# A change to a kernel

A Trainium2 kernel in raw Bass. Each change is traced through the code before it is run; then its result is given, and at the end why.

## The inputs

The reference program's inputs, by name, type and shape:

~~~text
x: float32 [2, 1024, 256]
ctx_1024: float32 [2, 77, 256]
mask_BxS2_bk0: bool [2, 77]
g_xattn: float32 [1]
g_ffn: float32 [1]
L0_xattn_W: float32 [256, 256]
L0_xattn_b: float32 [256]
L0_ffn_w_router: float32 [256, 8]
L0_ffn_fc1_w: float32 [8, 256, 512]
L0_ffn_fc2_w: float32 [8, 256, 256]
L0_ffn_gate_w: float32 [256, 512]
L0_ffn_up_w: float32 [256, 512]
L0_ffn_down_w: float32 [512, 256]
~~~

## The kernel

This version passes the check below. Parts that the changes do not touch are left out, as marked.

~~~python
import concourse.bass as bass
from concourse import mybir
from contextlib import ExitStack
F32 = mybir.dt.float32
F32R = mybir.dt.float32r
BF16 = mybir.dt.bfloat16
I32 = mybir.dt.int32
U8 = mybir.dt.uint8
ALU = mybir.AluOpType
ACT = mybir.ActivationFunctionType
X = mybir.AxisListType.X
P = 128
B, S, D = 2, 1024, 256
J = 77
E, I = 8, 256
F = 512
TOK = B * S
NT = TOK // P
TB = S // P
NG = 8
GT = NT // NG
GN = GT * P
K = D // P
FC = F // P
NS = 4
SN = TOK // NS
ST = SN // P
UNITS = NS * FC
REGION = TOK + P
PAD_ROW = E * REGION
ROW = D + 4
N_TILES = (2 * TOK + E * (P - 1)) // P
NOWHERE = 1.0e6
BIG = 1.0e30
EPS = 1e-5
SCH = 6
WCH = 3 * E
CHUNKS = SCH + WCH
SLOTS = 4
LOADS = 8
SMALL = 2 + K + K * E
NH = 2
HT = NT // NH
IN_A = 7
HELD = 3
U0 = UNITS - HELD
MID = tuple(IN_A + 2 * i for i in range(5))
LAST = tuple(range(CHUNKS - 3, CHUNKS))
LATER = {3: 1, 4: 1, 5: 1, 6: 1, 7: 1, 8: 2, 9: 2, 10: 3, 11: 3}
ORDER = list(range(SCH + 8)) + list(range(SCH + 12, CHUNKS)) + list(range(SCH + 8, SCH + 12))
def build(nc, x, ctx_t, ctx_in, mask, small, W_t, chunks, out):
    rows = nc.dram_tensor("rows", [PAD_ROW + P, ROW], F32).ap()
    parts = nc.dram_tensor("parts", [2 * TOK, D], F32).ap()
    x_v = x.rearrange("b (p t) d -> b p t d", t=TB)
    out_v = out.rearrange("b (p t) d -> b p t d", t=TB)
    parts_v = parts.rearrange("(k b p t) d -> k b p t d", k=2, b=B, t=TB)
    with ExitStack() as ctx:
        here = [16640]
        def at_byte(name, shape, dt, byte):
            return nc.alloc_sbuf_tensor_at(name, shape, dt, offset=byte)
        def sb(name, shape, dt=F32):
            n = 1
            for d in shape[1:]:
                n *= d
            n *= 2 if dt is BF16 else 1 if dt is U8 else 4
            h = at_byte(name, shape, dt, here[0])
            here[0] += (n + 31) // 32 * 32
            return h
        def sem(name):
            return ctx.enter_context(nc.semaphore(name))
# ... lines 71 to 78 left out
        hrows_at = here[0]
        hrows = sb("hrows", [P, NT, ROW])
        ht_hi_at = here[0]
        ht_hi = sb("ht_hi", [P, K, TOK], F32R)
# ... lines 83 to 126 left out
        before = sb("before", [P, P], BF16)
# ... lines 128 to 167 left out
        t_w = sb("t_w", [P, N_TILES], I32)
        t_off = sb("t_off", [P, N_TILES], I32)
        t_offf = sb("t_offf", [P, N_TILES])
        dst_tmp = sb("dst_tmp", [P, N_TILES])
        dst = sb("dst", [P, N_TILES], I32)
        w_t = sb("w_t", [P, N_TILES])
        pad_rows = sb("pad_rows", [P, ROW])
        assert here[0] <= 229376, here[0]
        bank = [ctx.enter_context(nc.psum_tensor(f"bank{i}", [P, 512], F32)) for i in range(8)]
        GU = ((bank[0], bank[1]), (bank[2], bank[3]))
        BD = ((bank[4], bank[7]), (bank[5], bank[6]), (bank[4], bank[7]), (bank[5], bank[6]))
        BP = (bank[1], bank[7])
        M_H, M_Y, M_A, M_X = (bank[0], bank[1]), (bank[4], bank[7]), bank[3], bank[2]
        names = """const_i const_c const_r const_m stats1 mean1 var_first pre1 rstd1 xn_first xn_ready yp_ps yp_r tanh_g tg_half mask_b wr_h wr_l
            xt_ps xt_h xt_l wt_h wt_l y_h y_l xp_ps xp sc_ps sc_in sc_max sc_exp eT_ps eT_h eT_l mt_ps s_inv resid stats2 mean2 pre2 pow2 rstd2 h_ready
            hT_ps ht_h ht_l lg_ps lg_read rt picked rank_ps placed wts low_expert w_sign w_tanh fields slots t_expm scattered pads tb tiles_known
            chunk_h chunk_lp chunk_lv gate_ps up_ps sil prod act_h act_l dn_ps dn_added
            xT_ps xT_h xT_l h1_ps m_sil m_prod aT_ps aT_h aT_l y2_ps y_sb dst_t dst_f w_f
            low_added done last_ps outs""".split()
        s = {n: sem(n) for n in names}
        x_in = [sem(f"x_in{g}") for g in range(NG)]
        small_in, wt_in, yT_in, y_in, mask_in = (sem(n) for n in ("small_in", "wt_in", "yT_in", "y_in", "mask_in"))
        chunk_in = [sem(f"chunk_in{i}") for i in range(CHUNKS // 2)]
        tile_in = [sem(f"tile_in{i}") for i in range(LOADS)]
        part_out = [sem(f"part_out{i}") for i in range(SLOTS)]
        low_in = [sem(f"low_in{g}") for g in range(NS)]
        high_in = [sem(f"high_in{g}") for g in range(NS)]
        def after(eng, name, value):
            if not (isinstance(value, int) and value <= 0):
                eng.wait_ge(s[name], value)
        def bc_mid(ap, n):
            return ap.unsqueeze(1).broadcast_to([ap.shape[0], n, ap.shape[1]])
        def bc_last(ap, n):
            return ap.unsqueeze(2).broadcast_to([ap.shape[0], ap.shape[1], n])
        def at(t3, i):
            return t3[:, bass.ds(i, 1), :].rearrange("p a d -> p (a d)")
        def batch_of(g):
            return g // (NG // B)
        def chunk_bufs(i):
            c = ORDER[i]
            raw_, hi_, lo_ = (sw_raw, sw_hi, sw_lo) if c < SCH else (ew_raw, ew_hi, ew_lo)
            c = c if c < SCH else c - SCH
            return raw_[:, c, :], hi_[:, c, :], lo_[:, c, :]
        def by_pool(i):
            return i < IN_A or i in MID + LAST
        def chunks_at(slot_):
            return 1 if 1 <= slot_ <= IN_A else 0
        def cut_lo(eng, i):
            after(eng, "chunk_h", i + 1)
            raw_, hi_, lo_ = chunk_bufs(i)
            eng.tensor_tensor(out=lo_, in0=raw_, in1=hi_.bitcast(F32), op=ALU.subtract)\
                .then_inc(s["chunk_lp" if by_pool(i) else "chunk_lv"], 1)
        block = ctx.enter_context(nc.Block())
        @block.sync
        def _(sp):
            def load_x(g):
                b, t = g // (NG // B), GT * (g % (NG // B))
                sp.dma_start(acc[:, GT * g:GT * g + GT, :], x_v[b, :, t:t + GT, :]).then_inc(x_in[g], 16)
            sp.dma_start(acc[0:P // 2, 0:GT, :], x_v[0, 0:P // 2, 0:GT, :]).then_inc(x_in[0], 16)
            load_x(1)
            sp.dma_start(sm[:], small).then_inc(small_in, 16)
            sp.dma_start(mrow[:], mask).then_inc(mask_in, 16)
            sp.wait_ge(x_in[0], 32)
            for g in range(2, NG):
                load_x(g)
            for i in range(0, CHUNKS, 2):
                c = ORDER[i]
                to = sw_raw[:, c:c + 2, :] if c < SCH else ew_raw[:, c - SCH:c - SCH + 2, :]
                sp.dma_start(to, chunks[c:c + 2].rearrange("c p n -> p c n")).then_inc(chunk_in[i // 2], 16)
            after(sp, "const_r", 6)
            sp.dma_start(rows[PAD_ROW:PAD_ROW + P, :], pad_rows[:]).then_inc(s["pads"], 16)
            after(sp, "tb", 2)
            for e in range(E):
                c = sp.value_load(cnti[0:1, 0, e:e + 1], min_val=0, max_val=TOK)
                sp.dma_start(rows[bass.ds(c + e * REGION, P), :], pad_rows[:]).then_inc(s["pads"], 16)
            after(sp, "pads", 16 * (E + 1))
            after(sp, "scattered", 16 * 2 * NT)
            after(sp, "tiles_known", 3)
            for t in range(N_TILES):
                after(sp, "xT_ps", t - LOADS + 1)
                after(sp, "w_f", t - LOADS + 1)
                off = sp.value_load(t_off[0:1, t:t + 1], min_val=0, max_val=PAD_ROW)
                sp.dma_start(hrows[:, t % LOADS, :], rows[bass.ds(off, P), :]).then_inc(tile_in[t % LOADS], 16)
            for part, landed, buf in ((0, low_in, low_buf), (1, high_in, high_buf)):
                least = (TOK if part == 0 else 2 * TOK) // P // SLOTS
                n = [sp.value_load(turns_n[0:1, part, p:p + 1], min_val=16 * least, max_val=16 * N_TILES)
                     for p in range(SLOTS)]
                for p in range(SLOTS):
                    sp.wait_ge(part_out[p], n[p])
                for g in range(NS):
                    b, t = g // (NS // B), ST * (g % (NS // B))
                    sp.dma_start(buf[:, ST * g:ST * g + ST, :], parts_v[part, b, :, t:t + ST, :])\
                        .then_inc(landed[g], 16)
            for g in range(NS - 1):
                after(sp, "done", g + 1)
                b, t = g // (NS // B), ST * (g % (NS // B))
                sp.dma_start(out_v[b, :, t:t + ST, :], acc[:, ST * g:ST * g + ST, :]).then_inc(s["outs"], 16)
            after(sp, "dn_added", TOK // P)
            sp.dma_start(out_v[B - 1, :, TB - 2:TB, :], acc[:, NT - 2:NT, :]).then_inc(s["outs"], 16)
            for p in range(SLOTS):
                sp.wait_ge(part_out[p], 16 * ((N_TILES + SLOTS - 1 - p) // SLOTS))
            after(sp, "outs", 16 * (NS + 1))
        @block.gpsimd
        def _(pool):
            pool.memset(ident[:], 0.0).then_inc(s["const_i"], 1)
            pool.memset(half[:], -0.5).then_inc(s["const_m"], 1)
            pool.wait_ge(s["const_i"], 1)
            pool.affine_select(out=ident[:], in_=ident[:], compare_op=ALU.not_equal, fill=1.0, base=0,
                               pattern=[[-1, P]], channel_multiplier=1).then_inc(s["const_i"], 1)
            pool.wait_ge(s["const_m"], 1)
            pre = {"1": 0, "2": 0}
# ... lines 279 to 285 left out
            def rstd_first(g0, g1):
                pool.wait_ge(s["mean1"], g1)
                rstd("1", slice(GT * g0, GT * g1), ve1, mv1, nm1, rs1).then_inc(s["rstd1"], g1 - g0)
# ... lines 289 to 304 left out
            pool.memset(ones[:], 1.0).then_inc(s["const_c"], 1)
            norm_first(1)
            rstd_first(2, 3)
            def constants():
                pool.wait_ge(s["const_c"], 1)
                pool.affine_select(out=before[:], in_=ones[:], compare_op=ALU.is_gt, fill=0.0, base=0,
                                   pattern=[[1, P]], channel_multiplier=-1).then_inc(s["const_c"], 1)
                for t_, step_, n_, base_, by_row in ((e_m8, 1, E, -E, 0), (e_reg, REGION, E, 0, 0),
                                                     (tix, 1, N_TILES, 0, 0), (e9, 1, E + 1, 0, 0),
                                                     (down3, -1, SLOTS, SLOTS - 1, 0)):
                    pool.iota(t_[:], pattern=[[step_, n_]], base=base_, channel_multiplier=by_row,
                              allow_small_or_imprecise_dtypes=True).then_inc(s["const_c"], 1)
                pool.iota(hrows[:, :, D].rearrange("p (b t) -> p b t", b=B), pattern=[[S, B], [1, TB]], base=0,
                          channel_multiplier=TB, allow_small_or_imprecise_dtypes=True).then_inc(s["const_r"], 1)
                pool.memset(pad_rows[:, 0:D], 0.0).then_inc(s["const_r"], 1)
                pool.memset(pad_rows[:, D:D + 1], NOWHERE).then_inc(s["const_r"], 1)
                pool.memset(pad_rows[:, D + 1:ROW], 0.0).then_inc(s["const_r"], 3)
            def weight_fields(h):
                sl = slice(HT * h, HT * h + HT)
                after(pool, "tg_half", 2)
                after(pool, "w_tanh", h + 1)
                pool.tensor_scalar(hrows[:, sl, D + 2], wsm[:, 3, sl], tgh[:, 0:1], tgh[:, 0:1], ALU.mult, ALU.add)\
                    .then_inc(s["fields"], 1)
                pool.tensor_scalar(hrows[:, sl, D + 3], wsm[:, 3, sl], tgh[:, 1:2], None, ALU.mult)\
                    .then_inc(s["fields"], 1)
            def scatter(h, n0, n1):
                if n0 == 0:
                    after(pool, "h_ready", HT * (h + 1))
                    after(pool, "fields", 2 * (h + 1))
                    after(pool, "low_expert", h + 1)
                    after(pool, "const_r", 6)
                    after(pool, "slots", h + 1)
                for n in range(n0, n1):
                    k, i = n % 2, n // 2
                    pool.indirect_dma_start(
                        out=rows, out_offset=bass.IndirectOffsetOnAxis(ap=slot[:, h, k, i:i + 1], axis=0),
                        in_=hrows[:, HT * h + i, :], in_offset=None, bounds_check=PAD_ROW - 1, oob_is_err=False,
                    ).then_inc(s["scattered"], 16)
            done = 0
# ... lines 344 to 384 left out
        def _(a):
# ... lines 386 to 389 left out
            def hi(out_, in_, name):
                return a.activation(out_, in_, ACT.Identity).then_inc(s[name], 1)
            def cut_hi(i):
                a.wait_ge(chunk_in[i // 2], 16)
                if i == IN_A:
                    after(a, "mt_ps", NG)
                if i == CHUNKS - 4:
                    after(a, "tiles_known", 3)
                hi(chunk_bufs(i)[1], chunk_bufs(i)[0], "chunk_h")
# ... lines 399 to 403 left out
            def cut_context():
                a.wait_ge(y_in, 16)
                after(a, "tanh_g", 1)
                a.activation(y_hi[:], y_raw[:], ACT.Identity, scale=tg[0:J, 0:1]).then_inc(s["y_h"], 1)
            def context_relu():
                after(a, "yp_ps", 1)
                for o in range(K):
                    a.activation(yp[:, o, :], bank[5][:, o * B * J:(o + 1) * B * J], ACT.Relu, bias=bcol[:, o:o + 1])\
                        .then_inc(s["yp_r"], 1)
            def copy_xt(g):
                after(a, "xt_ps", g + 1)
                after(a, "xp_ps", K * (g - 1))
                hi(xt_hi[g % 2][:].rearrange("p k n -> p (k n)"), bank[0][:], "xt_h")
            def project_relu(g):
                after(a, "sc_ps", g - 1)
                for o in range(K):
                    after(a, "xp_ps", K * g + o + 1)
                    a.activation(xp[g % 2][:, o, :], BP[o][:, 0:GN], ACT.Relu, bias=bcol[:, o:o + 1])\
                        .then_inc(s["xp"], 1)
            def softmax_exp(g):
                after(a, "sc_max", g + 1)
                for j in range(GT):
                    i = GT * g + j
                    a.activation(s_in[g % 2][:, j, :], s_in[g % 2][:, j, :], ACT.Exp, bias=s_max[:, i:i + 1],
                                 accum_out=s_sum[:, i:i + 1]).then_inc(s["sc_exp"], 1)
            def copy_eT(g):
                after(a, "eT_ps", g + 1)
                after(a, "mt_ps", g - 1)
                hi(eT_hi[g % 2][:], bank[3][0:J, 0:GN], "eT_h")
            def norm_second(g):
                after(a, "rstd2", g + 1)
                for j in range(GT):
                    i = GT * g + j
                    a.activation(hrows[:, i, 0:D], acc[:, i, :], ACT.Identity, bias=nb2[:, i:i + 1],
                                 scale=rs2[:, i:i + 1]).then_inc(s["h_ready"], 1)
            def turn_h(g):
                after(a, "hT_ps", g + 1)
                hi(ht_hi[:, :, g * GN:(g + 1) * GN], bank[5][:].rearrange("p (k n) -> p k n", k=K), "ht_h")
            def silu(n):
                after(a, "gate_ps", n + 1)
                after(a, "act_l", n - 1)
                a.activation(act[:, n % 2, :], GU[n % 2][0][:], ACT.Silu).then_inc(s["sil"], 1)
            def silu_hi(n):
                after(a, "prod", n + 1)
                after(a, "dn_ps", n - 1)
                hi(act_hi[:, n % 2, :], act[:, n % 2, :], "act_h")
            def weight_tanh(h):
                sl = slice(HT * h, HT * h + HT)
                after(a, "wts", 3 * (h + 1))
                a.activation(wsm[:, 3, sl], wsm[:, 2, sl], ACT.Tanh).then_inc(s["w_tanh"], 1)
            done = 0
            copy_xt(0)
            context_relu()
            cut_context()
            for t in range(NG):
                if t > 4:
                    norm_second(t - 3)
                if t == 4:
                    turn_h(0)
                if 0 <= t - 1:
                    softmax_exp(t - 1)
                project_relu(t)
                if t == 4:
                    norm_second(1)
                if t <= 3:
                    copy_xt(t + 1)
                if 0 <= t - 1:
                    copy_eT(t - 1)
                if t == 3:
                    norm_second(0)
                if 4 <= t < NG - 1:
                    copy_xt(t + 1)
                if 0 <= t - 4:
                    turn_h(t - 3)
                for i in range(done, done + chunks_at(t)):
                    cut_hi(i)
                done += chunks_at(t)
            norm_second(NG - 3)
            turn_h(NG - 3)
            softmax_exp(NG - 1)
            copy_eT(NG - 1)
            weight_tanh(0)
            silu(0)
            norm_second(NG - 2)
            silu(1)
            silu_hi(0)
            turn_h(NG - 2)
            silu_hi(1)
            norm_second(NG - 1)
            silu(2)
            turn_h(NG - 1)
            silu_hi(2)
            i = IN_A
            for n in range(3, U0 - 1):
                if n == 5:
                    weight_tanh(1)
                silu(n)
                more = 3 if n < 8 else 2
                for j in range(i, i + more):
                    cut_hi(j)
                i += more
                silu_hi(n)
            def m_x(t, p):
                after(a, "xT_ps", t + 1)
                after(a, "h1_ps", t - 1)
                hi(m_xt_hi[:, p, :], M_X[:, 0:D], "xT_h")
            def m_silu(t, p):
                after(a, "h1_ps", t + 1)
                after(a, "aT_ps", t - 1)
                a.activation(act[:, p, 0:I], M_H[p][:, 0:I], ACT.Silu).then_inc(s["m_sil"], 1)
            def m_a(t, p):
                after(a, "aT_ps", t + 1)
                after(a, "y2_ps", t - 1)
                hi(act_hi[:, p, 0:I], M_A[:, 0:I], "aT_h")
            def m_y(t, p):
                after(a, "y2_ps", t + 1)
                after(a, "w_f", t + 1)
                if t >= SLOTS:
                    a.wait_ge(part_out[t % SLOTS], 16 * (t // SLOTS))
                a.activation(y_out[:, t % SLOTS, :], M_Y[p][:, 0:D], ACT.Identity, scale=w_t[:, t:t + 1])\
                    .then_inc(s["y_sb"], 1)
            silu(U0 - 1)
# ... lines 526 to 550 left out
            after(a, "dn_added", TOK // P - 2)
            a.dma_start(out_v[B - 1, :, TB - ST:TB - 2, :], acc[:, NT - ST:NT - 2, :]).then_inc(s["outs"], 16)
        @block.vector
        def _(v):
            TT, TS, STT = v.tensor_tensor, v.tensor_scalar, v.scalar_tensor_tensor
            def lo(out_, in_, hi_, name):
                return TT(out_, in_, hi_.bitcast(F32), ALU.subtract).then_inc(s[name], 1)
            def stats_first(g):
                v.wait_ge(x_in[g], 16 if g else 32)
                for j in range(GT):
                    v.bn_stats(st1[:, GT * g + j, :], acc[:, GT * g + j, :]).then_inc(s["stats1"], 1)
                v.wait_ge(s["stats1"], GT * g + GT)
                for j in range(GT):
                    ins = v.bn_aggr(mv1[:, GT * g + j, :], st1[:, GT * g + j, :])
                ins.then_inc(s["mean1"], 1)
            def softmax_in(g):
                after(v, "sc_ps", g + 1)
                after(v, "eT_ps", g - 1)
                TT(s_in[g % 2][:], bank[2][:, 0:GT * J].rearrange("p (t j) -> p t j", t=GT),
                   bc_mid(mbias[:, batch_of(g), :], GT), ALU.add).then_inc(s["sc_in"], 1)
                after(v, "sc_in", g + 1)
                v.tensor_reduce(s_max[:, GT * g:GT * g + GT], s_in[g % 2][:], X, ALU.max, negate=True)\
                    .then_inc(s["sc_max"], 1)
            def softmax_out(g):
                sl = slice(GT * g, GT * g + GT)
                after(v, "sc_exp", GT * (g + 1))
                v.reciprocal(s_inv[:, sl], s_sum[:, sl]).then_inc(s["s_inv"], 1)
            def residual(g):
                after(v, "mt_ps", g + 1)
                after(v, "s_inv", g + 1)
                for j in range(GT):
                    i = GT * g + j
                    STT(out=acc[:, i, :], in0=bank[4][:, j * D:j * D + D], scalar=s_inv[:, i:i + 1], in1=acc[:, i, :],
                        op0=ALU.mult, op1=ALU.add).then_inc(s["resid"], 1)
            def stats_second(g):
                for j in range(GT):
                    after(v, "resid", GT * g + j + 1)
                    v.bn_stats(st2[:, GT * g + j, :], acc[:, GT * g + j, :]).then_inc(s["stats2"], 1)
                after(v, "stats2", GT * g + GT)
                for j in range(GT):
                    ins = v.bn_aggr(mv2[:, GT * g + j, :], st2[:, GT * g + j, :])
                ins.then_inc(s["mean2"], 1)
            def turn_x(g):
                after(v, "xt_h", g + 1)
                lo(xt_lo[g % 2][:].rearrange("p k n -> p (k n)"), bank[0][:],
                   xt_hi[g % 2][:].rearrange("p k n -> p (k n)"), "xt_l")
            def turn_e(g):
                after(v, "eT_h", g + 1)
                lo(eT_lo[g % 2][:], bank[3][0:J, 0:GN], eT_hi[g % 2][:], "eT_l")
            def turn_h(g):
                after(v, "ht_h", g + 1)
                sl = slice(g * GN, (g + 1) * GN)
                lo(ht_lo[:, :, sl], bank[5][:].rearrange("p (k n) -> p k n", k=K), ht_hi[:, :, sl], "ht_l")
            def product(n):
                after(v, "sil", n + 1)
                after(v, "up_ps", n + 1)
                TT(act[:, n % 2, :], act[:, n % 2, :], GU[n % 2][1][:], ALU.mult).then_inc(s["prod"], 1)
            def product_lo(n):
                after(v, "act_h", n + 1)
                after(v, "dn_ps", n - 1)
                lo(act_lo[:, n % 2, :], act[:, n % 2, :], act_hi[:, n % 2, :], "act_l")
# ... lines 612 to 659 left out
            def second_choice(h):
                sl = slice(HT * h, HT * h + HT)
                then(STT(out=lg[:], in0=oh[:, 0], scalar=-BIG, in1=lg[:], op0=ALU.mult, op1=ALU.add))
                top(h, 1)
                TT(pick[:, sl, :], oh[:, 0], oh[:, 1], ALU.add).then_inc(s["picked"], 1)
            def weigh(h):
                sl = slice(HT * h, HT * h + HT)
                after(v, "picked", h + 1)
                TT(wsm[:, 0, sl], idx[:, 0, sl], idx[:, 1, sl], ALU.is_lt).then_inc(s["wts"], 1)
                TT(wsm[:, 1, sl], mx[:, 0, sl], mx[:, 1, sl], ALU.subtract).then_inc(s["wts"], 1)
                TT(hrows[:, sl, D + 1], idx[:, 0, sl], idx[:, 1, sl], ALU.min).then_inc(s["low_expert"], 1)
                after(v, "wts", 3 * h + 2)
                STT(out=wsm[:, 2, sl], in0=wsm[:, 0, sl], scalar=-0.5, in1=wsm[:, 1, sl], op0=ALU.add, op1=ALU.mult)\
                    .then_inc(s["wts"], 1)
            def slots(h, ps):
                after(v, "rank_ps", h + 1)
                rk = ps[:, 0:HT * E].rearrange("p (t e) -> p t e", e=E)
                TT(place[:], rk, bc_mid(e_reg[:], HT), ALU.add).then_inc(s["placed"], 1)
                after(v, "placed", h + 1)
                then(TT(q[:].rearrange("p k t e -> p k (t e)"), oh[:].rearrange("p k t e -> p k (t e)"),
                        bc_mid(place[:].rearrange("p t e -> p (t e)"), 2), ALU.mult))
                then(v.tensor_reduce(slotf[:], q[:], X, ALU.add))
                v.tensor_copy(slot[:, h], slotf[:]).then_inc(s["slots"], 1)
            def cut_later(u):
                mine = [i for i in range(IN_A, CHUNKS) if i not in MID + LAST]
                first = sum(m for w, m in LATER.items() if w < u)
                for i in mine[first:first + LATER.get(u, 0)]:
                    cut_lo(v, i)
                    after(v, "chunk_lv", mine.index(i) + 1)
            turn_x(1)
            after(v, "mask_b", 1)
            for t in range(1, NG):
                softmax_in(t - 1)
                if 2 <= t:
                    residual(t - 2)
                if 0 <= t - 2:
                    stats_second(t - 2)
                if t == 4:
                    turn_h(0)
                if t == 1:
                    after(v, "y_h", 1)
                    STT(out=y_lo[:], in0=y_raw[:], scalar=tg[0:J, 0:1], in1=y_hi[:].bitcast(F32), op0=ALU.mult,
                        op1=ALU.subtract).then_inc(s["y_l"], 1)
                    stats_first(4)
                if t == NG - 1:
                    after(v, "const_c", 7)
                    read_logits(0)
                softmax_out(t - 1)
                if t == 2:
                    stats_first(5)
                if t <= 2:
                    turn_x(t + 1)
                if t == NG - 1:
                    first_choice(0)
                turn_e(t - 1)
                if 3 <= t < NG - 1:
                    turn_x(t + 1)
                if t == 3:
                    stats_first(6)
                if t == 4:
                    stats_first(7)
                if 0 <= t - 4:
                    turn_h(t - 3)
            softmax_in(NG - 1)
            second_choice(0)
            weigh(0)
            turn_e(NG - 1)
            turn_h(NG - 3)
            slots(0, bank[7])
            residual(NG - 2)
            stats_second(NG - 2)
            softmax_out(NG - 1)
            product(0)
            residual(NG - 1)
            stats_second(NG - 1)
            product_lo(0)
            product(1)
            turn_h(NG - 2)
            product_lo(1)
            product(2)
            turn_h(NG - 1)
            product_lo(2)
            read_logits(1)
            first_choice(1)
            product(3)
            second_choice(1)
            product_lo(3)
            cut_later(3)
            weigh(1)
            product(4)
            cut_later(4)
            slots(1, bank[5])
            v.tensor_copy(cnt[:], bank[5][:, HT * E:(HT + 1) * E]).then_inc(s["tb"], 1)
            product_lo(4)
            product(5)
            add_down(0)
            cut_later(5)
            product_lo(5)
            n["tb"] = 1
            v.wait_ge(s["tb"], 1)
# ... lines 760 to 799 left out
            def m_x(t, p):
                after(v, "xT_h", t + 1)
                lo(m_xt_lo[:, p, :], M_X[:, 0:D], m_xt_hi[:, p, :], "xT_l")
            def m_dst(t):
# ... lines 804 to 808 left out
                after(v, "dst_t", t + 1)
                TT(dst[:, t:t + 1], dst_tmp[:, t:t + 1], hrows[:, i, D:D + 1], ALU.add).then_inc(s["dst_f"], 1)
                STT(out=w_t[:, t:t + 1], in0=dst_tmp[:, t:t + 1], scalar=hrows[:, i, D + 3:D + 4],
                    in1=hrows[:, i, D + 2:D + 3], op0=ALU.mult, op1=ALU.add).then_inc(s["w_f"], 1)
            def m_prod(t, p):
                after(v, "m_sil", t + 1)
                TT(act[:, p, 0:I], act[:, p, 0:I], M_H[p][:, I:2 * I], ALU.mult).then_inc(s["m_prod"], 1)
            def m_a(t, p):
                after(v, "aT_h", t + 1)
                lo(act_lo[:, p, 0:I], M_A[:, 0:I], act_hi[:, p, 0:I], "aT_l")
            product(U0 - 1)
            m_x(0, 0)
            product_lo(U0 - 1)
            m_x(1, 1)
            m_dst(0)
            m_prod(0, 0)
            m_x(2, 0)
            add_down(NS - 2)
            m_prod(1, 1)
            m_a(0, 0)
# ... lines 829 to 838 left out
            def add_low(g):
                sl = slice(ST * g, ST * g + ST)
                v.wait_ge(low_in[g], 16)
                after(v, "dn_added", ST * min(g + 1, NS - 1))
                TT(acc[:, sl, :], acc[:, sl, :], low_buf[:, sl, :], ALU.add).then_inc(s["low_added"], 1)
            def add_high(g):
                sl = slice(ST * g, ST * g + ST)
                v.wait_ge(high_in[g], 16)
                after(v, "low_added", g + 1)
                TT(acc[:, sl, :], acc[:, sl, :], high_buf[:, sl, :], ALU.add).then_inc(s["done"], 1)
            add_low(0)
            add_low(1)
            add_low(2)
            product(U0)
            add_low(3)
            product_lo(U0)
            product(U0 + 1)
            product_lo(U0 + 1)
            add_high(0)
            product(U0 + 2)
            add_high(1)
            product_lo(U0 + 2)
            add_high(2)
            add_high(3)
            after(v, "done", NS)
            add_down(NS - 1)
        @block.tensor
        def _(pe):
            both = lambda h, l, *ix: (h[ix], l[ix])
            full_ = slice(None)
            def mm3(ps, lhs, rhs, n, first=True, last=True, lone=True):
                i, total, ins = 0, 3 * n, None
                for k in range(n):
                    (lh, ll), (rh, rl) = lhs(k), rhs(k)
                    for a, b in ((lh, rh), (lh, rl), (ll, rh)):
                        ins = pe.matmul(ps, a, b, start=first and i == 0, stop=last and i == total - 1,
                                        skip_group_check=not lone)
                        i += 1
                return ins
            def project_context():
                pe.wait_ge(wt_in, 16)
                pe.wait_ge(yT_in, 16)
                for o in range(K):
                    for k in range(K):
                        ins = pe.matmul(bank[5][:, o * B * J:(o + 1) * B * J], wt[:, k, o * P:o * P + P], yT[:, k, :],
                                        start=k == 0, stop=k == K - 1)
                ins.then_inc(s["yp_ps"], 1)
            def turn_x(g):
                after(pe, "xn_first", GT)
                after(pe, "xn_ready", GT * g)
                after(pe, "xt_l", g)
                for k in range(K):
                    for j in range(GT):
                        ins = pe.transpose(bank[0][:, k * GN + j * P:k * GN + j * P + P],
                                           xn[g % 2][:, j, k * P:(k + 1) * P], ident[:])
                ins.then_inc(s["xt_ps"], 1)
            def project(g):
                after(pe, "wt_l", 1)
                after(pe, "xt_h", g + 1)
                after(pe, "xp", K * g)
                for i, (w_, x_) in enumerate(((wt_hi, xt_hi), (wt_lo, xt_hi), (wt_hi, xt_lo))):
                    if i == 2:
                        after(pe, "xt_l", g + 1)
                    for o in range(K):
                        for k in range(K):
                            ins = pe.matmul(BP[o][:, 0:GN], w_[:, k, o * P:o * P + P], x_[g % 2][:, k, :],
                                            start=i == 0 and k == 0, stop=i == 2 and k == K - 1, skip_group_check=True)
                        if i == 2:
                            ins.then_inc(s["xp_ps"], 1)
            def scores(g):
                after(pe, "xp", K * (g + 1))
                after(pe, "yp_r", K)
                after(pe, "sc_in", g)
                b = batch_of(g)
                for j in range(GT):
                    for k in range(K):
                        ins = pe.matmul(bank[2][:, j * J:(j + 1) * J], xp[g % 2][:, k, j * P:j * P + P],
                                        yp[:, k, b * J:(b + 1) * J], start=k == 0, stop=k == K - 1)
                ins.then_inc(s["sc_ps"], 1)
            def turn_e(g):
                after(pe, "sc_exp", GT * (g + 1))
                after(pe, "eT_l", g)
                for j in range(GT):
                    ins = pe.transpose(bank[3][0:J, j * P:(j + 1) * P], s_in[g % 2][:, j, :], ident[:])
                ins.then_inc(s["eT_ps"], 1)
            def matched(g):
                after(pe, "y_l", 1)
                after(pe, "eT_l", g + 1)
                after(pe, "resid", GT * g)
                b = batch_of(g)
                for j in range(GT):
                    ins = mm3(bank[4][:, j * D:j * D + D],
                              lambda k: both(eT_hi[g % 2], eT_lo[g % 2], full_, slice(j * P, j * P + P)),
                              lambda k: both(y_hi, y_lo, full_, b, full_), 1)
                ins.then_inc(s["mt_ps"], 1)
            def turn_h(g):
                after(pe, "h_ready", GT * (g + 1))
                after(pe, "yp_r", K)
                after(pe, "ht_l", g)
                for k in range(K):
                    for j in range(GT):
                        ins = pe.transpose(bank[5][:, k * GN + j * P:k * GN + j * P + P],
                                           hrows[:, GT * g + j, k * P:(k + 1) * P], ident[:])
                ins.then_inc(s["hT_ps"], 1)
            def router(g):
                after(pe, "ht_l", g + 1)
                for j in range(GT):
                    i = GT * g + j
                    at_ = i * 2 * E
                    for k in range(K):
                        pe.matmul(bank[6][:, at_:at_ + 2 * E], ht_hi[:, k, i * P:(i + 1) * P], wr[:, k, :],
                                  start=k == 0, stop=False, skip_group_check=True)
                        ins = pe.matmul(bank[6][:, at_:at_ + E], ht_lo[:, k, i * P:(i + 1) * P], wr[:, k, 0:E],
                                        start=False, stop=k == K - 1, skip_group_check=True)
                ins.then_inc(s["lg_ps"], 1)
# ... lines 954 to 961 left out
            def rank_first(ps):
                after(pe, "picked", 1)
                rank_in_tile(0, ps)
                for j in range(HT - 1):
                    ins = rank_past(0, ps, j)
                ins.then_inc(s["rank_ps"], 1)
            def shared_in(ps, n, c, name):
                g, f = n // FC, n % FC
                mm3(ps[:], lambda k: both(sw_hi, sw_lo, full_, c + k, slice(f * P, f * P + P)),
                    lambda k: both(ht_hi, ht_lo, full_, k, slice(g * SN, (g + 1) * SN)), K).then_inc(s[name], 1)
            def gate(n):
                after(pe, "ht_l", (SN // GN) * (n // FC + 1))
                after(pe, "chunk_lp", 4)
                after(pe, "prod", n - 1)
                shared_in(GU[n % 2][0], n, 0, "gate_ps")
            def up(n):
                shared_in(GU[n % 2][1], n, 2, "up_ps")
            def gate_up(n):
                gate(n)
                up(n)
            def gate_up_down(n, m):
                g, f = n // FC, n % FC
                e, b = m // FC, m % FC
                after(pe, "ht_l", (SN // GN) * (g + 1))
                after(pe, "prod", n - 1)
                fs, gs = slice(f * P, f * P + P), slice(g * SN, (g + 1) * SN)
                gate_to, up_to = GU[n % 2]
                rest = [(k, x_, y_) for k in range(K) for x_, y_ in ((sw_hi, ht_hi), (sw_hi, ht_lo), (sw_lo, ht_hi))]
                if n == 5:
                    after(pe, "picked", NH)
                for i, (k, x_, y_) in enumerate(rest):
                    ins = pe.matmul(gate_to[:], x_[:, k, fs], y_[:, k, gs], start=i == 0, stop=i == len(rest) - 1,
                                    skip_group_check=True)
                    if i == len(rest) - 1:
                        ins.then_inc(s["gate_ps"], 1)
                    if n == 5:
                        if i == 0:
                            rank_in_tile(1, bank[5])
                        for j in range(3 * i, min(3 * i + 3, NT)):
                            ins = rank_past(1, bank[5], j)
                if n == 5:
                    ins.then_inc(s["rank_ps"], 1)
                after(pe, "act_l", m + 1)
                down_may_write(e, b)
                for i, (k, x_, y_) in enumerate(rest):
                    ins = pe.matmul(up_to[:], x_[:, 2 + k, fs], y_[:, k, gs], start=i == 0, stop=i == len(rest) - 1,
                                    skip_group_check=True)
                    if i == len(rest) - 1:
                        ins.then_inc(s["up_ps"], 1)
                    for j2 in (2 * i, 2 * i + 1):
                        j, way = j2 // 3, j2 % 3
                        a_, w_ = ((act_hi, sw_hi), (act_hi, sw_lo), (act_lo, sw_hi))[way]
                        ins = pe.matmul(BD[e][j // 2][:, (j % 2) * D:(j % 2) * D + D], a_[:, m % 2, j * P:j * P + P],
                                        w_[:, 4 + b // 2, (b % 2) * D:(b % 2) * D + D],
                                        start=b == 0 and j % 2 == 0 and way == 0, stop=b == FC - 1 and way == 2,
                                        skip_group_check=True)
                ins.then_inc(s["dn_ps"], 1)
            def down_may_write(g, f):
                if f == 0 and g == 1:
                    after(pe, "tb", 1)
                elif f == 0:
                    after(pe, "dn_added", ST * (g - 1))
            def down(n):
                g, f = n // FC, n % FC
                after(pe, "chunk_lp", SCH)
                after(pe, "act_l", n + 1)
                down_may_write(g, f)
                for j in range(ST):
                    ins = mm3(BD[g][j // 2][:, (j % 2) * D:(j % 2) * D + D],
                              lambda k: both(act_hi, act_lo, full_, n % 2, slice(j * P, j * P + P)),
                              lambda k: both(sw_hi, sw_lo, full_, 4 + f // 2, slice((f % 2) * D, (f % 2) * D + D)),
                              1, first=f == 0 and j % 2 == 0, last=f == FC - 1, lone=False)
                    if n == UNITS - 1 and j % 2 == 1:
                        ins.then_inc(s["last_ps"], 1)
                if n < UNITS - 1:
                    ins.then_inc(s["dn_ps"], 1)
            after(pe, "const_i", 2)
            for _ in range(14):
                pe.matmul(bank[2][:, 0:P], ident[:], ident[:], start=True, stop=True)
            project_context()
            turn_x(0)
            for t in range(NG):
                if 0 <= t - 1:
                    scores(t - 1)
                if 2 <= t:
                    matched(t - 2)
                if t == 4:
                    turn_h(0)
                if t == NG - 1:
                    router(t - 4)
                project(t)
                if t + 1 < NG:
                    turn_x(t + 1)
                if 0 <= t - 1 < 4:
                    turn_e(t - 1)
                if 4 <= t:
                    turn_h(t - 3)
                if 4 <= t - 1:
                    turn_e(t - 1)
                if t == 4:
                    after(pe, "wr_l", 1)
                if 0 <= t - 4 and t < NG - 1:
                    router(t - 4)
            gate(0)
            scores(NG - 1)
            matched(NG - 2)
            turn_h(NG - 3)
            up(0)
            turn_e(NG - 1)
            after(pe, "lg_read", 1)
            router(NG - 4)
            after(pe, "const_c", 2)
            rank_first(bank[7])
            gate(1)
            router(NG - 3)
            matched(NG - 1)
            up(1)
            gate(2)
            turn_h(NG - 2)
            up(2)
            router(NG - 2)
            turn_h(NG - 1)
            after(pe, "resid", NT)
            after(pe, "placed", 1)
            down(0)
            router(NG - 1)
            for n in range(3, U0 - 1):
                gate_up_down(n, n - 2)
            def m_turn_x(t, p):
                i = t % LOADS
                pe.wait_ge(tile_in[i], 16 * (t // LOADS + 1))
                after(pe, "xT_l", t)
                for k in range(K):
                    ins = pe.transpose(M_X[:, k * P:(k + 1) * P], hrows[:, i, k * P:(k + 1) * P], ident[:])
                ins.then_inc(s["xT_ps"], 1)
            def expert_of(t):
                return nc.values_load(t_w[0:1, bass.ds(t, 1)], engines=(mybir.EngineType.PE,), min_val=0,
                                      max_val=E - 1, skip_runtime_bounds_check_because="t_w is held to 0..E-1")
            def weights(e, c, lo_, hi_):
                return tuple(at(w, 3 * e + c)[:, lo_:hi_] for w in (ew_hi, ew_lo))
            def m_up(t, p, e):
                after(pe, "xT_l", t + 1)
                after(pe, "m_prod", t - 1)
                mm3(M_H[p][:], lambda k: both(m_xt_hi, m_xt_lo, full_, p, slice(k * P, k * P + P)),
                    lambda k: weights(e, k, 0, 512), K).then_inc(s["h1_ps"], 1)
            def m_turn_a(t, p):
                after(pe, "m_prod", t + 1)
                after(pe, "aT_l", t)
                for k in range(K):
                    ins = pe.transpose(M_A[:, k * P:(k + 1) * P], act[:, p, k * P:(k + 1) * P], ident[:])
                ins.then_inc(s["aT_ps"], 1)
            def m_down(t, p, e):
                after(pe, "aT_l", t + 1)
                after(pe, "y_sb", t - 1)
                mm3(M_Y[p][:, 0:D], lambda k: both(act_hi, act_lo, full_, p, slice(k * P, k * P + P)),
                    lambda k: weights(e, 2, k * D, k * D + D), K).then_inc(s["y2_ps"], 1)
            after(pe, "slots", NH)
            after(pe, "tb", 1)
            gate_up(U0 - 1)
# ... lines 1121 to 1131 left out
            m_turn_x(2, 0)
            down(U0 - 1)
            after(pe, "prod", U0)
            e.append(expert_of(1))
# ... lines 1136 to 1139 left out
            m_up(2, 0, e[2])
            after(pe, "dn_added", ST * 3)
            for t in range(2, N_TILES):
                p = t % 2
# ... lines 1144 to 1146 left out
                m_down(t - 2, p, e[t - 2])
                if t + 1 < N_TILES:
                    e.append(expert_of(t + 1))
                    m_up(t + 1, 1 - p, e[t + 1])
            m_turn_a(N_TILES - 1, (N_TILES - 1) % 2)
            for t in (N_TILES - 2, N_TILES - 1):
                m_down(t, t % 2, e[t])
            after(pe, "aT_l", N_TILES)
            gate_up(U0)
            after(pe, "m_prod", N_TILES)
            gate_up(U0 + 1)
            down(U0)
            gate_up(U0 + 2)
            down(U0 + 1)
            down(U0 + 2)
def kernel(**inputs):
    import numpy as _np
    import concourse.bacc as _bacc
    from concourse import mybir as _mybir
    from concourse.bass_utils import run_bass_kernel_spmd as _run
    get = lambda name: _np.ascontiguousarray(inputs[name])
    nc = _bacc.Bacc("TRN2", target_bir_lowering=False, num_devices=1)
    ctx = get("ctx_1024")
    by_part = lambda a: a.reshape(a.shape[0] // P, P, -1).transpose(1, 0, 2)
    small = _np.concatenate([
        _np.broadcast_to(get("g_xattn").reshape(1, 1), (P, 1)), _np.broadcast_to(get("g_ffn").reshape(1, 1), (P, 1)),
        get("L0_xattn_b").reshape(K, P).T, by_part(get("L0_ffn_w_router")).reshape(P, K * E)], axis=1)
    up = lambda a: a.reshape(-1, P, 512)
    down = lambda a: a.reshape(-1, 2, P, D).transpose(0, 2, 1, 3).reshape(-1, P, 512)
    fc1, fc2 = get("L0_ffn_fc1_w"), get("L0_ffn_fc2_w")
    ew = _np.concatenate([fc1.reshape(E, K, P, 512), down(fc2).reshape(E, 1, P, 512)], axis=1).reshape(WCH, P, 512)
    arrays = {
        "x": get("x"),
        "ctx_t": by_part(ctx.transpose(2, 0, 1).reshape(D, B * J)),
        "ctx": ctx.transpose(1, 0, 2),
        "mask": _np.broadcast_to(get("mask_BxS2_bk0")[None], (P, B, J)),
        "small": small,
        "W_t": by_part(get("L0_xattn_W").T),
        "chunks": _np.concatenate([up(get("L0_ffn_gate_w")), up(get("L0_ffn_up_w")), down(get("L0_ffn_down_w")), ew]),
    }
    arrays = {f"in_{name}": _np.ascontiguousarray(a) for name, a in arrays.items()}
    args = [nc.dram_tensor(name, a.shape, _mybir.dt.from_np(a.dtype), kind="ExternalInput").ap()
            for name, a in arrays.items()]
    args.append(nc.dram_tensor("out_0", (2, 1024, 256), _mybir.dt.float32, kind="ExternalOutput").ap())
    build(nc, *args)
    r = _run(nc, [arrays], core_ids=[0])
    return r.results[0]["out_0"]
~~~

## The check

Each version is built for the chip and then run in the instruction-level simulator with its race detector on. The run must end, and the outputs must be finite and agree with the reference within bounds. A version can fail by a data race, a semaphore race, a deadlock, NaN or inf, wrong values, a read of memory that it has not written, or a refusal by the build. The simulator fills memory that was never written with NaN and refuses most reads of bytes that still belong to an earlier tile.

## Change 1, to the kernel above

~~~diff
--- before.py
+++ after.py
@@ -456,15 +456,11 @@
             context_relu()
             cut_context()
             for t in range(NG):
-                if t > 4:
-                    norm_second(t - 3)
-                if t == 4:
-                    turn_h(0)
+                if 4 <= t:
+                    turn_h(t - 4)
                 if 0 <= t - 1:
                     softmax_exp(t - 1)
                 project_relu(t)
-                if t == 4:
-                    norm_second(1)
                 if t <= 3:
                     copy_xt(t + 1)
                 if 0 <= t - 1:
@@ -473,17 +469,18 @@
                     norm_second(0)
                 if 4 <= t < NG - 1:
                     copy_xt(t + 1)
-                if 0 <= t - 4:
-                    turn_h(t - 3)
+                if 4 <= t:
+                    norm_second(t - 3)
                 for i in range(done, done + chunks_at(t)):
                     cut_hi(i)
                 done += chunks_at(t)
             norm_second(NG - 3)
-            turn_h(NG - 3)
             softmax_exp(NG - 1)
+            turn_h(NG - 4)
             copy_eT(NG - 1)
             weight_tanh(0)
             silu(0)
+            turn_h(NG - 3)
             norm_second(NG - 2)
             silu(1)
             silu_hi(0)
@@ -690,12 +687,12 @@
             after(v, "mask_b", 1)
             for t in range(1, NG):
                 softmax_in(t - 1)
+                if 4 <= t:
+                    turn_h(t - 4)
                 if 2 <= t:
                     residual(t - 2)
                 if 0 <= t - 2:
                     stats_second(t - 2)
-                if t == 4:
-                    turn_h(0)
                 if t == 1:
                     after(v, "y_h", 1)
                     STT(out=y_lo[:], in0=y_raw[:], scalar=tg[0:J, 0:1], in1=y_hi[:].bitcast(F32), op0=ALU.mult,
@@ -718,15 +715,14 @@
                     stats_first(6)
                 if t == 4:
                     stats_first(7)
-                if 0 <= t - 4:
-                    turn_h(t - 3)
             softmax_in(NG - 1)
             second_choice(0)
             weigh(0)
+            residual(NG - 2)
+            turn_h(NG - 4)
             turn_e(NG - 1)
+            slots(0, bank[7])
             turn_h(NG - 3)
-            slots(0, bank[7])
-            residual(NG - 2)
             stats_second(NG - 2)
             softmax_out(NG - 1)
             product(0)
@@ -1036,28 +1032,26 @@
                 if n < UNITS - 1:
                     ins.then_inc(s["dn_ps"], 1)
             after(pe, "const_i", 2)
-            for _ in range(14):
+            for _ in range(10):
                 pe.matmul(bank[2][:, 0:P], ident[:], ident[:], start=True, stop=True)
+            turn_x(0)
             project_context()
-            turn_x(0)
             for t in range(NG):
                 if 0 <= t - 1:
                     scores(t - 1)
                 if 2 <= t:
                     matched(t - 2)
-                if t == 4:
-                    turn_h(0)
+                if 4 <= t:
+                    turn_h(t - 4)
+                project(t)
                 if t == NG - 1:
                     router(t - 4)
-                project(t)
-                if t + 1 < NG:
+                if t < 4 and t + 1 < NG:
                     turn_x(t + 1)
-                if 0 <= t - 1 < 4:
+                if 0 <= t - 1:
                     turn_e(t - 1)
-                if 4 <= t:
-                    turn_h(t - 3)
-                if 4 <= t - 1:
-                    turn_e(t - 1)
+                if 4 <= t and t + 1 < NG:
+                    turn_x(t + 1)
                 if t == 4:
                     after(pe, "wr_l", 1)
                 if 0 <= t - 4 and t < NG - 1:
@@ -1065,27 +1059,30 @@
             gate(0)
             scores(NG - 1)
             matched(NG - 2)
-            turn_h(NG - 3)
+            turn_h(NG - 4)
             up(0)
             turn_e(NG - 1)
             after(pe, "lg_read", 1)
-            router(NG - 4)
             after(pe, "const_c", 2)
             rank_first(bank[7])
             gate(1)
+            router(NG - 4)
+            turn_h(NG - 3)
+            up(1)
             router(NG - 3)
             matched(NG - 1)
-            up(1)
             gate(2)
             turn_h(NG - 2)
             up(2)
-            router(NG - 2)
-            turn_h(NG - 1)
             after(pe, "resid", NT)
             after(pe, "placed", 1)
             down(0)
+            router(NG - 2)
+            turn_h(NG - 1)
+            down(1)
             router(NG - 1)
-            for n in range(3, U0 - 1):
+            gate_up(3)
+            for n in range(4, U0 - 1):
                 gate_up_down(n, n - 2)
             def m_turn_x(t, p):
                 i = t % LOADS
~~~

### Trace

1. Hunks, in order.
- ACT loop: `turn_h(t - 4)` now opens each trip from t=4, and `norm_second(t - 3)` moves to the end of the trip. Touches bank5, ht_hi, hrows, `hT_ps`, `ht_h`, `rstd2`, `h_ready`.
- ACT tail: `turn_h(NG - 4)` comes after `softmax_exp(NG - 1)` and before `copy_eT(NG - 1)`; `turn_h(NG - 3)` comes after `silu(0)`.
- DVE loop: `turn_h(t - 4)` after `softmax_in`; the later turn_h is dropped. Touches bank5, ht_lo, `ht_l`.
- DVE tail: order is residual(6), turn_h(4), turn_e(7), slots(0), turn_h(5), stats_second(6). Touches bank4, bank5, bank3, bank7.
- PE head: 10 warm matmuls instead of 14 (bank2); turn_x(0) (bank0) before project_context (bank5).
- PE loop: turn_h(t-4) before project; router(3) after project(7); turn_e before turn_x from t=4.
- PE tail: router(4), turn_h(5), up(1) are placed before router(5) and matched(7); down(1) and gate_up(3) are taken out of the joint loop. Touches bank0 to bank7.

2. Constants: NT=16, NG=8, GT=2, GN=256, K=2, FC=4, SN=512, UNITS=16, U0=13. Are all groups still done once? ACT norm_second: 0 at t=3, then 1,2,3,4 at t=4..7, then 5,6,7. turn_h on ACT, DVE and PE: 0..3 in the loop, then 4,5,6,7 in the tail. PE router: 0,1,2 at t=4..6, 3 at t=7, then 4..7. Previously the joint loop ran (3,1)..(11,9); now down(1), gate_up(3), then (4,2)..(11,9). Down units 0..9 are covered once, and counts of `dn_ps`, `gate_ps` and `up_ps` are kept.

3. PE head: does putting turn_x(0) first make a cycle? turn_x(0) waits `after(pe, "xn_first", GT)`. ACT issues copy_xt(0) (`xt_ps` 1), then context_relu (`yp_ps` 1), the same order as PE now has. The producer of xn_first is in left-out lines, but no printed line makes it need `yp_ps`. Ten warm matmuls feed no semaphore. No fault seen.

4. Middle trip t=4: does the new order lock? PE: scores(3), matched(2), turn_h(0) waiting `h_ready` 2. ACT norm_second(0) ran at t=3, its statistics coming from DVE stats_second(0) at t=2. project(4) needs `xt_h` 5 (ACT copy_xt(4), t=3) and `xt_l` 5 (DVE turn_x(4), t=3). turn_e(3) needs `sc_exp` 8; ACT reaches softmax_exp(3) after turn_h(0), whose `hT_ps` 1 is already issued on PE. DVE turn_h(0) waits `ht_h` 1, then residual(2) takes `mt_ps` 3. turn_x(5) needs `xt_l` 5. router(0) needs `ht_l` 1. All are met.

5. Last trip t=7: turn_h(3) on PE needs `h_ready` 8 (ACT norm_second(3), t=6) and `ht_l` 3 (DVE turn_h(2), t=6). router(3) needs `ht_l` 4, given by DVE after softmax_in(6). The read_logits body is left out, but its call follows turn_h(3) on DVE and router(3) needs nothing later than that. Bank5 reuse is guarded by `after(pe, "ht_l", g)`; DVE's ht_l follows ACT's ht_h through `after(v, "ht_h", g + 1)`, so both readers are finished. It closes.

6. Tail, deadlock. PE turn_h(4) needs `h_ready` 10, from ACT norm_second(4) at t=7. DVE residual(6) needs `mt_ps` 7, issued before it on PE. ACT copy_eT(7) follows turn_h(4) and needs `eT_ps` 8; PE turn_e(7) needs `sc_exp` 16 and `eT_l` 7, both reachable. slots(0) needs `rank_ps` 1. PE turn_h(5) needs `h_ready` 12 (norm_second(5), issued before softmax_exp(7)). DVE turn_h(5) needs `ht_h` 6, after silu(0). stats_second(6) then frees norm_second(6); matched(7) frees residual(7); norm_second(7) feeds turn_h(7). down(1) needs `act_l` 2, which DVE gives before product(2). No cycle.

7. Tail, PSUM banks, one write at a time.
- gate(0) writes bank0: project(7) waited `xt_l` 8, so the xt readers are done.
- up(0) writes bank1 and rank_first writes bank7: scores(7) waited `xp` 16, so project_relu(7) has read BP.
- gate(1) writes bank2: turn_e(7) waited `sc_exp` 16, which follows softmax_in(7).
- up(1) writes `GU[1][1]`, which is bank[3]. See step 8.
- down(0) writes bank4 and bank7 after `resid` 16 and `placed` 1; down(1) adds to the same banks. Between them router(6) touches bank6 and turn_h(7) bank5, so their first-write flags cannot clear bits of bank4 or bank7.

8. Who still reads bank3 when up(1) issues? turn_e(7) transposes into `bank[3][0:J, j * P:(j + 1) * P]`. Its readers are ACT `hi(eT_hi[g % 2][:], bank[3][0:J, 0:GN], "eT_h")` and DVE `lo(eT_lo[g % 2][:], bank[3][0:J, 0:GN], ...)`. Completion of both is told by `eT_l` 8. Before the change matched(7), with `after(pe, "eT_l", g + 1)`, stood ahead of up(1). Now it stands after it, and up(n) itself has no wait.

9. Do other waits between turn_e(7) and up(1) cover the reads?
- `lg_read` 1: from read_logits(0) in the t=7 trip, earlier on DVE than turn_e(7).
- `const_c` 2: Pool, unrelated.
- `picked` 1: second_choice(0), before turn_e(7) on DVE.
- gate(1): `ht_l` 2, `chunk_lp` 4, `prod` 0; none concerns group 7 of eT.
- router(4): `ht_l` 5, incremented by DVE turn_h(4), which in the new order is issued just before turn_e(7). On ACT, turn_h(4) also precedes copy_eT(7).
- turn_h(5): `h_ready` 12, from norm_second(5), which precedes softmax_exp(7) on ACT; `ht_l` 5 again; `yp_r` old.
The rank_in_tile and rank_past bodies are left out; nothing printed shows a wait on eT in them. So neither copy_eT(7) nor DVE turn_e(7) is ordered before up(1).

10. Does the overlap matter physically? up(1) writes `GU[1][1][:]`, all 128 partitions and 512 columns, over 77 partitions by 256 columns being read. By the Trainium skill's page on PSUM, a TensorE write beside a ScalarE or VectorE read of the same bank and quadrant raises a collision and spoils the read; only semaphores order them. PE program order helps nothing, since the readers are on other queues. If the write came early, eT_hi and eT_lo would be wrong too, but the unordered access comes first.

11. Remaining: down(1) needs no new `down_may_write` wait, since f=1. gate_up(3) waits `prod` 2, which frees bank2 and bank3 from silu(1) and product(1). The rank work at n=5 is unchanged.

12. Weighing: counts, bank4/5/6/7 reuse and progress close. The one fault found is up(1) overwriting bank3 while group 7's transposed scores are still to be read by ACT and DVE, because the `eT_l` 8 wait moved behind it with matched(7). The missing order holds on every schedule, so the race detector should report it; wrong values would be only a consequence. Forecast: a data race on bank3.

Verdict before the run: it fails with a data race (chance of passing: 6 in 100).

### Result

The version failed with a data race.

~~~text
PsumBankConflict: PSUM bank conflict (core 0): PE WRITE(bank3) and the earlier Activation READ(bank3) both use PSUM bank 3, partitions 0-31, and nothing orders them: the earlier instruction is Activation instruction #82 and engine PE is only synchronized with Activation instructions through #81.
Prior Instruction I-1661 : ACT Activation wait:S[mt_ps]>=6 out=[dt.float32r@eT_hi1_81_set:[[256, 77], [1, 256]]] in=[dt.float32@bank3_set:[[512, 77], [1, 256]], 0, 1, 0] func=ActivationFunctionType.Identity  update:S[eT_h]++1
Current Instruction I-3830 :  PE Matmult out=[dt.float32@bank3_set:[[512, 128], [1, 512]]] in=[dt.float32r@ht_hi_55_set:[[4096, 128], [1, 512]], dt.float32r@sw_hi_51_set+1152:[[3072, 128], [1, 128]]] start_tensor_calc=True stop_tensor_calc=False tile_size=(128, 128) tile_position=(0, 0) 
~~~

## Trying a fix

Steps 8 and 9 found it. The Activation read I-1661, with `mt_ps` >= 6 and `eT_hi1`, is `copy_eT(7)`. The PE write I-3830, with `sw_hi` offset 1152 = 2*512 + 128, is `up(1)`. PE is synchronized through #81, not #82. `eT_l` 8 must precede `up(1)`.

~~~diff
--- before.py
+++ after.py
@@ -1069,4 +1069,5 @@
             router(NG - 4)
             turn_h(NG - 3)
+            after(pe, "eT_l", NG)
             up(1)
             router(NG - 3)
~~~

`eT_l` 8 follows the DVE read of bank3, which waits for `eT_h` 8 and so for the ACT read. Both readers need only PE work issued earlier, `turn_e(7)` included, so the wait adds no cycle and keeps the new order. Counts and space are unchanged. Bank0, bank2 and bank4 to bank7 appear ordered in the printed tail; the remaining risk is a second fault resting on left-out Pool or aliasing lines. Chance of passing: 87 in 100.

The patched version passed the check.

The run confirms that waiting for `eT_l` 8 before `up(1)` removes the conflict and that the program finishes with agreeing values; it was not run on a chip. The patch cures the fault and keeps the change's order. It gives up only `up(1)` starting before group 7's bank3 reads end, which was never safe. The remaining doubt about left-out Pool or aliasing lines showed no second fault.

## Why change 1 failed

By the Trainium skill's PSUM page, a TensorE write and a ScalarE or VectorE read of one bank and quadrant must be ordered by a semaphore. Before the change, `after(pe, "eT_l", g + 1)` in `matched(NG - 1)` supplied that order; `up(1)` has no wait of its own. So did `after(pe, "ht_l", g + 1)` in `router(NG - 3)`, because DVE raises `ht_l` to 6 only after its `turn_e(NG - 1)`. The change put `up(1)` ahead of both waits. By that page a chip would raise `PSUM_COLLISION` and spoil the read if they overlap (not run).

The trace in hindsight. The forecast before the first run was right. Steps 8 and 9 decided it: the wait left behind with `matched(7)`, then each wait before `up(1)` shown not to cover the reads. Steps 8 and 12 name only the wait in `matched(7)`; they miss that the `ht_l` 6 wait in `router(5)` also gave the order and was also moved behind `up(1)`. The message confirms the ACT half; the DVE half is the same gap by the code, but no run reports it. Step 9 rested partly on the left-out bodies of rank_in_tile and rank_past, which the result settles for ACT. The failing run stopped at the conflict and left part of the progress claims of step 6 open; the patched version, which keeps the new order, ran to the end and bears them out.

To carry over. When a PE block is moved ahead of another that waits, list what each passed wait ordered, also through other engines, and check that in every bank and quadrant the moved block writes, the last ACT and DVE accesses are still ordered before it.
